# Vector-engine slot-reuse waits for the product buffer `z` shared by the second and third CIN layers

A Trainium2 kernel in raw Bass, reviewed for correctness before it was run.

## The reference

~~~python
import numpy as np
import jax
import jax.numpy as jnp
def _softmax(x, axis=-1):
    return jax.nn.softmax(x, axis=axis)
def _gelu(x):
    return jax.nn.gelu(x, approximate=True)
def _silu(x):
    return jax.nn.silu(x)
def _sigmoid(x):
    return jax.nn.sigmoid(x)
def _layernorm(x, axis=-1, eps=1e-05):
    m = jnp.mean(x, axis=axis, keepdims=True)
    v = jnp.var(x, axis=axis, keepdims=True)
    return (x - m) / jnp.sqrt(v + eps)
def _scatter_add(tgt, idx, src, axis=0):
    return tgt.at[idx].add(src)
def _segment_sum(src, seg, n):
    return jax.ops.segment_sum(src, seg, n)
kernel_name = 'mk_dlrm_tower_d1_rec_r8_7e53a9'
def setup_inputs(seed: int=0):
    np.random.seed(seed)
    _w = jnp.asarray
    def _rec_inputs():
        import jax
        import jax.numpy as jnp
        _tk = jax.random.key(seed)
        dense_ctx = jax.random.normal(jax.random.fold_in(_tk, 190), (1024, 16), jnp.float32)
        ids = jnp.stack([jax.random.randint(jax.random.fold_in(_tk, 200 + f), (1024,), 0, v, jnp.int32) for f, v in enumerate([1250, 1000, 1000, 12500, 12500, 1250, 1000, 12500, 12500, 1250, 125000, 1000, 1250, 125000, 1250, 125000, 1250, 125000, 125000, 125000, 1000, 1000, 12500, 1000, 1250, 1250, 1000, 12500, 1000, 1000, 125000, 1250])], axis=1)
        tbl_0 = 0.05 * jax.random.normal(jax.random.fold_in(_tk, 500 + 0), (1250, 16), jnp.float32)
        tbl_1 = 0.05 * jax.random.normal(jax.random.fold_in(_tk, 500 + 1), (1000, 16), jnp.float32)
        tbl_2 = 0.05 * jax.random.normal(jax.random.fold_in(_tk, 500 + 2), (1000, 16), jnp.float32)
        tbl_3 = 0.05 * jax.random.normal(jax.random.fold_in(_tk, 500 + 3), (12500, 16), jnp.float32)
        tbl_4 = 0.05 * jax.random.normal(jax.random.fold_in(_tk, 500 + 4), (12500, 16), jnp.float32)
        tbl_5 = 0.05 * jax.random.normal(jax.random.fold_in(_tk, 500 + 5), (1250, 16), jnp.float32)
        tbl_6 = 0.05 * jax.random.normal(jax.random.fold_in(_tk, 500 + 6), (1000, 16), jnp.float32)
        tbl_7 = 0.05 * jax.random.normal(jax.random.fold_in(_tk, 500 + 7), (12500, 16), jnp.float32)
        tbl_8 = 0.05 * jax.random.normal(jax.random.fold_in(_tk, 500 + 8), (12500, 16), jnp.float32)
        tbl_9 = 0.05 * jax.random.normal(jax.random.fold_in(_tk, 500 + 9), (1250, 16), jnp.float32)
        tbl_10 = 0.05 * jax.random.normal(jax.random.fold_in(_tk, 500 + 10), (125000, 16), jnp.float32)
        tbl_11 = 0.05 * jax.random.normal(jax.random.fold_in(_tk, 500 + 11), (1000, 16), jnp.float32)
        tbl_12 = 0.05 * jax.random.normal(jax.random.fold_in(_tk, 500 + 12), (1250, 16), jnp.float32)
        tbl_13 = 0.05 * jax.random.normal(jax.random.fold_in(_tk, 500 + 13), (125000, 16), jnp.float32)
        tbl_14 = 0.05 * jax.random.normal(jax.random.fold_in(_tk, 500 + 14), (1250, 16), jnp.float32)
        tbl_15 = 0.05 * jax.random.normal(jax.random.fold_in(_tk, 500 + 15), (125000, 16), jnp.float32)
        tbl_16 = 0.05 * jax.random.normal(jax.random.fold_in(_tk, 500 + 16), (1250, 16), jnp.float32)
        tbl_17 = 0.05 * jax.random.normal(jax.random.fold_in(_tk, 500 + 17), (125000, 16), jnp.float32)
        tbl_18 = 0.05 * jax.random.normal(jax.random.fold_in(_tk, 500 + 18), (125000, 16), jnp.float32)
        tbl_19 = 0.05 * jax.random.normal(jax.random.fold_in(_tk, 500 + 19), (125000, 16), jnp.float32)
        tbl_20 = 0.05 * jax.random.normal(jax.random.fold_in(_tk, 500 + 20), (1000, 16), jnp.float32)
        tbl_21 = 0.05 * jax.random.normal(jax.random.fold_in(_tk, 500 + 21), (1000, 16), jnp.float32)
        tbl_22 = 0.05 * jax.random.normal(jax.random.fold_in(_tk, 500 + 22), (12500, 16), jnp.float32)
        tbl_23 = 0.05 * jax.random.normal(jax.random.fold_in(_tk, 500 + 23), (1000, 16), jnp.float32)
        tbl_24 = 0.05 * jax.random.normal(jax.random.fold_in(_tk, 500 + 24), (1250, 16), jnp.float32)
        tbl_25 = 0.05 * jax.random.normal(jax.random.fold_in(_tk, 500 + 25), (1250, 16), jnp.float32)
        tbl_26 = 0.05 * jax.random.normal(jax.random.fold_in(_tk, 500 + 26), (1000, 16), jnp.float32)
        tbl_27 = 0.05 * jax.random.normal(jax.random.fold_in(_tk, 500 + 27), (12500, 16), jnp.float32)
        tbl_28 = 0.05 * jax.random.normal(jax.random.fold_in(_tk, 500 + 28), (1000, 16), jnp.float32)
        tbl_29 = 0.05 * jax.random.normal(jax.random.fold_in(_tk, 500 + 29), (1000, 16), jnp.float32)
        tbl_30 = 0.05 * jax.random.normal(jax.random.fold_in(_tk, 500 + 30), (125000, 16), jnp.float32)
        tbl_31 = 0.05 * jax.random.normal(jax.random.fold_in(_tk, 500 + 31), (1250, 16), jnp.float32)
        _rk = jax.random.fold_in(_tk, 7)
        W_top1 = 0.0693375 * jax.random.normal(jax.random.fold_in(_tk, 801), (208, 512), jnp.float32)
        W_top2 = 0.0441942 * jax.random.normal(jax.random.fold_in(_tk, 802), (512, 256), jnp.float32)
        W_top3 = 0.0625 * jax.random.normal(jax.random.fold_in(_tk, 803), (256, 1), jnp.float32)
        b_top1 = jnp.zeros((512,), jnp.float32)
        b_top2 = jnp.zeros((256,), jnp.float32)
        return (dense_ctx, ids, tbl_0, tbl_1, tbl_2, tbl_3, tbl_4, tbl_5, tbl_6, tbl_7, tbl_8, tbl_9, tbl_10, tbl_11, tbl_12, tbl_13, tbl_14, tbl_15, tbl_16, tbl_17, tbl_18, tbl_19, tbl_20, tbl_21, tbl_22, tbl_23, tbl_24, tbl_25, tbl_26, tbl_27, tbl_28, tbl_29, tbl_30, tbl_31, W_top1, b_top1, W_top2, b_top2, W_top3)
    dense_ctx, ids, tbl_0, tbl_1, tbl_2, tbl_3, tbl_4, tbl_5, tbl_6, tbl_7, tbl_8, tbl_9, tbl_10, tbl_11, tbl_12, tbl_13, tbl_14, tbl_15, tbl_16, tbl_17, tbl_18, tbl_19, tbl_20, tbl_21, tbl_22, tbl_23, tbl_24, tbl_25, tbl_26, tbl_27, tbl_28, tbl_29, tbl_30, tbl_31, W_top1, b_top1, W_top2, b_top2, W_top3 = _rec_inputs()
    def _L0_rec_setup():
        import jax, jax.numpy as jnp
        import numpy as np
        B, M, D = (2048, 32, 16)
        LAYERS = [64, 64, 64]
        key = jax.random.key(seed)
        ks = jax.random.split(key, 4)
        inp = {'embeddings': jax.random.normal(ks[0], (B, M, D), dtype=jnp.float32)}
        hk_1 = M
        for i, hk in enumerate(LAYERS):
            scale = (2.0 / (M * hk_1 + hk)) ** 0.5
            inp[f'W{i}'] = jax.random.normal(ks[i + 1], (M, hk_1, hk), dtype=jnp.float32) * scale
            hk_1 = hk
        return inp
    _L0_rec_all = _L0_rec_setup()
    _L0_rec_in = {k: v for k, v in _L0_rec_all.items() if k in ('W0', 'W1', 'W2')}
    del _L0_rec_all
    return {'dense_ctx': dense_ctx, 'ids': ids, 'tbl_0': tbl_0, 'tbl_1': tbl_1, 'tbl_2': tbl_2, 'tbl_3': tbl_3, 'tbl_4': tbl_4, 'tbl_5': tbl_5, 'tbl_6': tbl_6, 'tbl_7': tbl_7, 'tbl_8': tbl_8, 'tbl_9': tbl_9, 'tbl_10': tbl_10, 'tbl_11': tbl_11, 'tbl_12': tbl_12, 'tbl_13': tbl_13, 'tbl_14': tbl_14, 'tbl_15': tbl_15, 'tbl_16': tbl_16, 'tbl_17': tbl_17, 'tbl_18': tbl_18, 'tbl_19': tbl_19, 'tbl_20': tbl_20, 'tbl_21': tbl_21, 'tbl_22': tbl_22, 'tbl_23': tbl_23, 'tbl_24': tbl_24, 'tbl_25': tbl_25, 'tbl_26': tbl_26, 'tbl_27': tbl_27, 'tbl_28': tbl_28, 'tbl_29': tbl_29, 'tbl_30': tbl_30, 'tbl_31': tbl_31, 'W_top1': W_top1, 'b_top1': b_top1, 'W_top2': W_top2, 'b_top2': b_top2, 'W_top3': W_top3, 'L0_rec_W0': _L0_rec_in['W0'], 'L0_rec_W1': _L0_rec_in['W1'], 'L0_rec_W2': _L0_rec_in['W2']}
def reference(dense_ctx, ids, tbl_0, tbl_1, tbl_2, tbl_3, tbl_4, tbl_5, tbl_6, tbl_7, tbl_8, tbl_9, tbl_10, tbl_11, tbl_12, tbl_13, tbl_14, tbl_15, tbl_16, tbl_17, tbl_18, tbl_19, tbl_20, tbl_21, tbl_22, tbl_23, tbl_24, tbl_25, tbl_26, tbl_27, tbl_28, tbl_29, tbl_30, tbl_31, W_top1, b_top1, W_top2, b_top2, W_top3, L0_rec_W0, L0_rec_W1, L0_rec_W2):
    import jax
    import jax.numpy as jnp
    def _L0_rec_ref(embeddings, W0, W1, W2):
        import jax, jax.numpy as jnp
        import numpy as np
        B, M, D = (2048, 32, 16)
        LAYERS = [64, 64, 64]
        x0 = embeddings
        xk = x0
        outs = []
        for W in (W0, W1, W2):
            xk = jax.nn.relu(jnp.einsum('bmd,bhd,mhk->bkd', x0, xk, W))
            outs.append(jnp.sum(xk, axis=2))
        return jnp.concatenate(outs, axis=1)
    e = jnp.stack([tbl_0[ids[:, 0]], tbl_1[ids[:, 1]], tbl_2[ids[:, 2]], tbl_3[ids[:, 3]], tbl_4[ids[:, 4]], tbl_5[ids[:, 5]], tbl_6[ids[:, 6]], tbl_7[ids[:, 7]], tbl_8[ids[:, 8]], tbl_9[ids[:, 9]], tbl_10[ids[:, 10]], tbl_11[ids[:, 11]], tbl_12[ids[:, 12]], tbl_13[ids[:, 13]], tbl_14[ids[:, 14]], tbl_15[ids[:, 15]], tbl_16[ids[:, 16]], tbl_17[ids[:, 17]], tbl_18[ids[:, 18]], tbl_19[ids[:, 19]], tbl_20[ids[:, 20]], tbl_21[ids[:, 21]], tbl_22[ids[:, 22]], tbl_23[ids[:, 23]], tbl_24[ids[:, 24]], tbl_25[ids[:, 25]], tbl_26[ids[:, 26]], tbl_27[ids[:, 27]], tbl_28[ids[:, 28]], tbl_29[ids[:, 29]], tbl_30[ids[:, 30]], tbl_31[ids[:, 31]]], axis=1)
    z = _L0_rec_ref(e, L0_rec_W0, L0_rec_W1, L0_rec_W2)
    z = z.reshape(z.shape[0], -1)
    h = jnp.concatenate([z, dense_ctx], axis=1)
    h = jnp.maximum(h @ W_top1 + b_top1, 0.0)
    h = jnp.maximum(h @ W_top2 + b_top2, 0.0)
    y = h @ W_top3
    return y
_drawn_inputs = setup_inputs
def setup_inputs(seed=0):
    import zlib
    import numpy as np
    out = dict(_drawn_inputs(seed))
    spreads = {'b_top1': (0.0, 2.0), 'b_top2': (0.0, 0.8)}
    factors = {'tbl_0': 8.0,
     'tbl_1': 8.0,
     'tbl_2': 8.0,
     'tbl_3': 8.0,
     'tbl_4': 8.0,
     'tbl_5': 8.0,
     'tbl_6': 8.0,
     'tbl_7': 8.0,
     'tbl_8': 8.0,
     'tbl_9': 8.0,
     'tbl_10': 8.0,
     'tbl_11': 8.0,
     'tbl_12': 8.0,
     'tbl_13': 8.0,
     'tbl_14': 8.0,
     'tbl_15': 8.0,
     'tbl_16': 8.0,
     'tbl_17': 8.0,
     'tbl_18': 8.0,
     'tbl_19': 8.0,
     'tbl_20': 8.0,
     'tbl_21': 8.0,
     'tbl_22': 8.0,
     'tbl_23': 8.0,
     'tbl_24': 8.0,
     'tbl_25': 8.0,
     'tbl_26': 8.0,
     'tbl_27': 8.0,
     'tbl_28': 8.0,
     'tbl_29': 8.0,
     'tbl_30': 8.0,
     'tbl_31': 8.0,
     'L0_rec_W0': 3.631,
     'L0_rec_W1': 8.0,
     'L0_rec_W2': 8.0,
     'dense_ctx': 7.422}
    for name, (base, spread) in spreads.items():
        noise = np.random.default_rng([zlib.crc32(name.encode()), seed]).standard_normal(out[name].shape)
        drawn = base * np.exp(spread * noise) if base else spread * noise
        out[name] = jnp.asarray(drawn.astype(out[name].dtype))
    for name, factor in factors.items():
        out[name] = (out[name] * factor).astype(out[name].dtype)
    return out
~~~

## The kernel before

This version failed with a data race:

~~~text
RaceCondition: Single-core race (core 0)
WRITE(z) without proper synchronization with prior op READ(z) which is PE instruction #37, but this WRITE is only synchronized with PE instructions through #36.
Prior Instruction I-2489 :  PE Matmult wait:S[z2_ready]>=1 out=[dt.float32@acc0_set:[[512, 64], [1, 256]]] in=[dt.float32@z_set:[[8192, 128], [1, 256]], dt.float32@w1_sb_set:[[1024, 128], [1, 64]]] start_tensor_calc=True stop_tensor_calc=False tile_size=(128, 64) tile_position=(0, 0) 
Current Instruction I-2075 : DVE TensorTensor wait:S[xk2_ready]>=3 out=[dt.float32@z_set:[[8192, 128], [1, 2048]]] in=[dt.float32@xb_set+4096:[[16384, 128], [1, 2048]], dt.float32@xk2_set:[[1024, 128], [0, 4], [1, 512]]] op=AluOpType.mult  update:S[z2_ready]++1
~~~

~~~python
from contextlib import ExitStack
import numpy as np
import concourse.bass as bass
from concourse import mybir
F32 = mybir.dt.float32
I32 = mybir.dt.int32
ALU = mybir.AluOpType
ACT = mybir.ActivationFunctionType
BATCH, FIELDS, DIM, HID = 1024, 32, 16, 64
P128 = 128
QUAD = 32
TILES = BATCH // P128
DPP = 4
PPT = DIM // DPP
PAIRS = TILES * PPT
COLS = DPP * P128
CHUNK = COLS // 2
ROT = P128 // FIELDS
L1_FULL = FIELDS // 2 // ROT
L1_TILES = L1_FULL + 1
WHEEL = FIELDS + FIELDS // 2
MT = FIELDS // 4
GROUP = 4
GROUPS = 2 * MT // GROUP
TPC = FIELDS // PPT
TOP1, TOP2 = 512, 256
M1, M2 = TOP1 // P128, TOP2 // P128
HALF = BATCH // 2
def build_program(nc, dense_t, ids, tables, w0_fwd, w0_bwd, w1_cin, w2_cin,
                  w_top1_z, w_top1_dense, b_top1, w_top2, b_top2, w_top3, y_out):
    ctx = ExitStack()
    with ctx:
        def sb(name, shape, dt=F32):
            return ctx.enter_context(nc.sbuf_tensor(name, shape, dt))
        def pb(name, shape):
            return ctx.enter_context(nc.psum_tensor(name, shape, F32))
        def sem(name):
            return ctx.enter_context(nc.semaphore(name))
        ids_sb = sb("ids_sb", [P128, FIELDS], I32)
        rows = sb("rows", [P128, FIELDS, DIM])
        rows4 = sb("rows4", [P128, DIM, 4, FIELDS])
        ident = sb("ident", [P128, P128])
        x4 = sb("x4", [P128, 2, COLS])
        rot = sb("rot", [P128, 2, L1_TILES, COLS])
        z1 = sb("z1", [P128, 2, L1_TILES, COLS])
        xb = sb("xb", [P128, PPT, MT, COLS])
        z = sb("z", [P128, GROUPS, GROUP, COLS])
        r = [sb(f"r{n}", [P128, PPT, CHUNK]) for n in (1, 2, 3)]
        zacc = [sb(f"zacc{n}", [P128, CHUNK]) for n in (1, 2, 3)]
        zsum = [sb(f"zsum{n}", [P128, BATCH]) for n in (1, 2, 3)]
        w0_sb = sb("w0_sb", [P128, L1_TILES, HID])
        w0b_sb = sb("w0b_sb", [P128, L1_FULL, HID])
        w1_sb = sb("w1_sb", [P128, 2 * MT, HID])
        w2_sb = sb("w2_sb", [P128, 2 * MT, HID])
        wt1_sb = sb("wt1_sb", [P128, 3, TOP1])
        wt1d_sb = sb("wt1d_sb", [DIM, TOP1])
        wt2_sb = sb("wt2_sb", [P128, M1, TOP2])
        wt3_sb = sb("wt3_sb", [P128, M2])
        bt1_sb = sb("bt1_sb", [P128, M1])
        bt2_sb = sb("bt2_sb", [P128, M2])
        dense_sb = sb("dense_sb", [DIM, BATCH])
        h1 = xb[:, 0, :, :].rearrange("p (h m) n -> p h m n", h=2)
        h2 = xb[:, 1, 0:2 * M2, :].rearrange("p (h m) n -> p h m n", h=2)
        y_sb = xb[0:1, 2, 0:2, :].rearrange("p h n -> p (h n)")
        wheel = nc.dram_tensor("wheel", (2, WHEEL, COLS), F32, kind="Internal").ap()
        xk = [pb(f"xk{n}", [P128, 2, COLS]) for n in (2, 3)]
        acc = [pb(f"acc{n}", [P128, COLS]) for n in range(2)]
        turned = pb("turned", [P128, COLS])
        tower = pb("tower", [P128, COLS])
        h1_ps = [xk[0][:, 0, :], xk[0][:, 1, :], xk[1][:, 0, :], xk[1][:, 1, :]]
        h2_ps = [acc[0][:, :], acc[1][:, :]]
        y_ps = [turned[0:1, :], tower[0:1, :]]
        ids_loaded = [sem(f"ids_loaded{c}") for c in range(PPT)]
        gathered = [sem(f"gathered{c}") for c in range(PPT)]
        gather_let_go = sem("gather_let_go")
        ident_zero, ident_ready = sem("ident_zero"), sem("ident_ready")
        cin_w_loaded = [sem("w0_loaded"), sem("w1_loaded"), sem("w2_loaded")]
        w0_ready = sem("w0_ready")
        tower_loaded = sem("tower_loaded")
        rows_spread = sem("rows_spread")
        pair_turned = sem("pair_turned")
        x4_ready = sem("x4_ready")
        wheel_stored = [sem(f"wheel_stored{s}") for s in range(2)]
        rot_loaded = [sem(f"rot_loaded{s}") for s in range(2)]
        xb_loaded = [sem(f"xb_loaded{s}") for s in range(PPT)]
        z1_ready = sem("z1_ready")
        l1_done = sem("l1_done")
        z_ready = [sem("z2_ready"), sem("z3_ready")]
        z_used = [sem("z2_used"), sem("z3_used")]
        r_ready = [sem(f"r{n}_ready") for n in (1, 2, 3)]
        xk_ready = [sem("xk2_ready"), sem("xk3_ready")]
        summed = [sem(f"summed{n}") for n in (1, 2, 3)]
        h1_done, h1_ready = sem("h1_done"), sem("h1_ready")
        h2_done, h2_ready = sem("h2_done"), sem("h2_ready")
        y_done, y_ready, y_stored = sem("y_done"), sem("y_ready"), sem("y_stored")
        def wait(eng, s, value):
            if not isinstance(value, int) or value > 0:
                eng.wait_ge(s, value)
        def in_range(t):
            return not isinstance(t, int) or 0 <= t < PAIRS
        def steps(eng, step, last):
            for tile in range(2):
                for j in range(PPT):
                    step(tile, j)
            with eng.Fori(2, last + 1) as tile:
                for j in range(PPT):
                    step(tile, j)
            for tile in range(last + 1, TILES + 2):
                for j in range(PPT):
                    step(tile, j)
        block = ctx.enter_context(nc.Block())
        @block.sync
        def _(sp):
            def load_ids(tile, c):
                sp.dma_start(ids_sb[:, TPC * c:TPC * (c + 1)],
                             ids[bass.ts(tile, P128), TPC * c:TPC * (c + 1)]).then_inc(ids_loaded[c], 16)
            for c in range(PPT):
                load_ids(0, c)
            sp.dma_start(w0_sb[:, 0:L1_FULL, :], w0_fwd[:, 0:L1_FULL, :]).then_inc(cin_w_loaded[0], 16)
            sp.dma_start(w0_sb[0:FIELDS, L1_FULL, :], w0_fwd[0:FIELDS, L1_FULL, :]).then_inc(cin_w_loaded[0], 16)
            sp.dma_start(w0b_sb[:, :, :], w0_bwd).then_inc(cin_w_loaded[0], 16)
            sp.dma_start(w1_sb[:, :, :], w1_cin).then_inc(cin_w_loaded[1], 16)
            sp.dma_start(w2_sb[:, :, :], w2_cin).then_inc(cin_w_loaded[2], 16)
            for dst, src in ((wt1_sb[:, :, :], w_top1_z), (wt1d_sb[:, :], w_top1_dense), (wt2_sb[:, :, :], w_top2),
                             (wt3_sb[:, :], w_top3), (bt1_sb[:, :], b_top1), (bt2_sb[:, :], b_top2),
                             (dense_sb[:, :], dense_t)):
                sp.dma_start(dst, src).then_inc(tower_loaded, 16)
            def step(tile, j):
                t = PPT * tile + j
                if in_range(t):
                    sp.wait_ge(x4_ready, t + 1)
                    wait(sp, z1_ready, 2 * (t - 2) + 2)
                    sp.dma_start(wheel[j % 2], x4[0:WHEEL, j % 2, :]).then_inc(wheel_stored[j % 2], 16)
                u = t - 1
                if in_range(u):
                    s, slot = (j - 1) % PPT, (j - 1) % 2
                    wait(sp, z_ready[1], GROUPS * (u - 4) + GROUPS)
                    for v in range(MT):
                        row = FIELDS * (v % 4) + 4 * v
                        sp.dma_start(xb[:, s, v, :],
                                     x4[row:row + 4, slot, :].unsqueeze(1).broadcast_to([4, QUAD, COLS]))\
                            .then_inc(xb_loaded[s], 16)
                if in_range(t):
                    slot = j % 2
                    sp.wait_ge(wheel_stored[slot], 16 * (2 * tile + j // 2 + 1))
                    for k in range(L1_FULL):
                        src = wheel[slot, ROT * k:, :]
                        src = bass.AP(src.tensor, src.offset, [[COLS, ROT], [COLS, FIELDS], [1, COLS]])
                        sp.dma_start(rot[:, slot, k, :], src).then_inc(rot_loaded[slot], 16)
                    sp.dma_start(rot[0:FIELDS, slot, L1_FULL, :], wheel[slot, ROT * L1_FULL:, :])\
                        .then_inc(rot_loaded[slot], 16)
                c = (j + 2) % PPT
                nxt = tile + (1 if j < 2 else 2)
                if not isinstance(nxt, int) or nxt < TILES:
                    sp.wait_ge(gathered[c], 16 * TPC * nxt)
                    load_ids(nxt, c)
            for c in range(2):
                sp.wait_ge(gathered[c], 16 * TPC)
                load_ids(1, c)
            steps(sp, step, TILES - 3)
            sp.wait_ge(y_ready, 2)
            sp.dma_start(y_out, y_sb).then_inc(y_stored, 16)
            sp.wait_ge(y_stored, 16)
        @block.gpsimd
        def _(pool):
            def gather(tile, c):
                pool.wait_ge(ids_loaded[c], 16 * (tile + 1))
                wait(pool, rows_spread, tile)
                pool.sem_inc(gather_let_go, 1)
                for n in range(TPC * c, TPC * (c + 1)):
                    pool.indirect_dma_start(
                        out=rows[:, n, :], out_offset=None, in_=tables[n],
                        in_offset=bass.IndirectOffsetOnAxis(ap=ids_sb[:, n:n + 1], axis=0),
                    ).then_inc(gathered[c], 16)
            def dim_sum(n, tile, jj):
                if jj == 0:
                    return
                pool.wait_ge(r_ready[n], PPT * tile + jj + 1)
                wait(pool, summed[n], 4 * tile + jj - 1)
                first = r[n][:, 0, :] if jj == 1 else zacc[n][:, :]
                pool.tensor_tensor(zacc[n][:, :], first, r[n][:, jj, :], ALU.add).then_inc(summed[n], 1)
                if jj == PPT - 1:
                    pool.wait_ge(summed[n], 4 * tile + jj)
                    pool.tensor_tensor(zsum[n][:, bass.ts(tile, P128)], zacc[n][:, 0:P128],
                                       zacc[n][:, P128:CHUNK], ALU.add).then_inc(summed[n], 1)
            for c in range(PPT):
                gather(0, c)
            pool.memset(ident[:, :], 0.0).then_inc(ident_zero, 1)
            pool.wait_ge(ident_zero, 1)
            pool.affine_select(out=ident[:, :], in_=ident[:, :], compare_op=ALU.not_equal, fill=1.0, base=0,
                               pattern=[[-1, P128]], channel_multiplier=1).then_inc(ident_ready, 1)
            def step(tile, j):
                t = PPT * tile + j - 1
                if in_range(t):
                    slot = (j - 1) % 2
                    pool.wait_ge(rot_loaded[slot], 16 * L1_TILES * (2 * tile + (j - 1) // 2 + 1))
                    pool.wait_ge(x4_ready, t + 1)
                    wait(pool, l1_done, t - 1)
                    pool.tensor_tensor(z1[:, slot, 0:L1_FULL, :],
                                       x4[:, slot, :].unsqueeze(1).broadcast_to([P128, L1_FULL, COLS]),
                                       rot[:, slot, 0:L1_FULL, :], ALU.mult).then_inc(z1_ready, 1)
                    pool.tensor_tensor(z1[0:FIELDS, slot, L1_FULL, :], x4[0:FIELDS, slot, :],
                                       rot[0:FIELDS, slot, L1_FULL, :], ALU.mult).then_inc(z1_ready, 1)
                if not isinstance(tile, int) or tile + 1 < TILES:
                    gather(tile + 1, j)
                for n in range(3):
                    lag = 4 + n
                    i, jj = tile + (j - lag) // PPT, (j - lag) % PPT
                    if not isinstance(i, int) or 0 <= i < TILES:
                        dim_sum(n, i, jj)
            steps(pool, step, TILES - 2)
        @block.scalar
        def _(act):
            def spread_rows(tile):
                for c in range(PPT):
                    act.wait_ge(gathered[c], 16 * TPC * (tile + 1))
                wait(act, pair_turned, PPT * tile)
                src = rows[:, :, :].rearrange("p m d -> p d m").unsqueeze(2).broadcast_to([P128, DIM, 4, FIELDS])
                nc.scalar.activation(rows4[:, :, :, :], src, ACT.Copy).then_inc(rows_spread, 1)
            def relu(n, t, tile, jj, done, done_at, bank):
                act.wait_ge(done, done_at)
                wait(act, summed[n], 4 * (tile - 1) + max(jj, 1))
                nc.scalar.activation(r[n][:, jj, :], acc[bank][:, 0:CHUNK], ACT.Relu).then_inc(r_ready[n], 1)
            def spread(n, t, jj):
                act.wait_ge(r_ready[n], t + 1)
                wait(act, z_ready[n], GROUPS * t)
                for u in range(2):
                    for c in range(2):
                        cols = slice(CHUNK * c, CHUNK * (c + 1))
                        if u == 0:
                            for q in (0, 2):
                                last = nc.scalar.activation(
                                    xk[n][QUAD * q:QUAD * (q + 2), u, cols], r[n][HID * c:HID * (c + 1), jj, :], ACT.Copy)
                        else:
                            for q in range(4):
                                k0 = HID * c + QUAD * ((q + u) % 2)
                                last = nc.scalar.activation(
                                    xk[n][QUAD * q:QUAD * (q + 1), u, cols], r[n][k0:k0 + QUAD, jj, :], ACT.Copy)
                    last.then_inc(xk_ready[n], 1)
            spread_rows(0)
            def step(tile, j):
                p = PPT * tile + j
                t = p - 2
                if in_range(t):
                    relu(0, t, tile + (j - 2) // PPT, (j - 2) % PPT, l1_done, t + 1, (3 * j) % 2)
                if in_range(p):
                    slot = j % 2
                    act.wait_ge(pair_turned, p + 1)
                    wait(act, z1_ready, 2 * (p - 2) + 2)
                    wait(act, rot_loaded[slot], 16 * L1_TILES * (2 * tile + j // 2))
                    back = (j - 2) % PPT
                    wait(act, xb_loaded[back], 16 * MT * (tile + (1 if j >= 2 else 0)))
                    nc.scalar.activation(x4[:, slot, :], turned[:, :], ACT.Copy).then_inc(x4_ready, 1)
                if in_range(t):
                    spread(0, t, (j - 2) % PPT)
                t = p - 3
                if in_range(t):
                    relu(1, t, tile + (j - 3) // PPT, (j - 3) % PPT, z_used[0], GROUPS * (t + 1), (3 * j + 1) % 2)
                    spread(1, t, (j - 3) % PPT)
                if j == PPT - 1 and (not isinstance(tile, int) or tile + 1 < TILES):
                    spread_rows(tile + 1)
                t = p - 4
                if in_range(t):
                    relu(2, t, tile - 1, j, z_used[1], GROUPS * (t + 1), (3 * j + 2) % 2)
            steps(act, step, TILES - 2)
            act.wait_ge(tower_loaded, 16 * 7)
            for half in range(2):
                for m in range(M1):
                    act.wait_ge(h1_done, M1 * half + m + 1)
                    nc.scalar.activation(h1[:, half, m, :], h1_ps[m], ACT.Relu, bias=bt1_sb[:, m:m + 1])\
                        .then_inc(h1_ready, 1)
            for half in range(2):
                for m in range(M2):
                    act.wait_ge(h2_done, M2 * half + m + 1)
                    nc.scalar.activation(h2[:, half, m, :], h2_ps[m], ACT.Relu, bias=bt2_sb[:, m:m + 1])\
                        .then_inc(h2_ready, 1)
            for half in range(2):
                act.wait_ge(y_done, half + 1)
                nc.scalar.activation(y_sb[:, HALF * half:HALF * (half + 1)], y_ps[half], ACT.Copy).then_inc(y_ready, 1)
        @block.vector
        def _(dve):
            dve.wait_ge(cin_w_loaded[0], 48)
            for lo, hi, a in ((QUAD, 2 * QUAD, 0), (2 * QUAD, P128, 0), (0, P128, 1)):
                b = L1_FULL if a else 1
                nc.vector.tensor_tensor(w0_sb[lo:hi, a:b, :], w0_sb[lo:hi, a:b, :], w0b_sb[lo:hi, a:b, :],
                                        ALU.add).then_inc(w0_ready, 1)
            def products(n, t, s, tile_s):
                dve.wait_ge(xb_loaded[s], 16 * MT * (tile_s + 1))
                for g in range(GROUPS):
                    u, v0 = g // 2, GROUP * (g % 2)
                    if g % 2 == 0:
                        dve.wait_ge(xk_ready[n], 2 * t + u + 1)
                    if n == 0:
                        wait(dve, z_used[1], GROUPS * (t - 2) + g + 1)
                    elif not (isinstance(t, int) and t == PAIRS - 1):
                        dve.wait_ge(z_used[0], GROUPS * (t + 1) + g + 1)
                    else:
                        dve.wait_ge(z_used[1], GROUPS * (t - 1) + g + 1)
                    nc.vector.tensor_tensor(z[:, g, :, :], xb[:, s, v0:v0 + GROUP, :],
                                            xk[n][:, u, :].unsqueeze(1).broadcast_to([P128, GROUP, COLS]),
                                            ALU.mult).then_inc(z_ready[n], 1)
            def step(tile, j):
                t = PPT * tile + j - 3
                if in_range(t):
                    products(0, t, (j - 3) % PPT, tile + (j - 3) // PPT)
                t = PPT * tile + j - 4
                if in_range(t):
                    products(1, t, j, tile - 1)
            steps(dve, step, TILES - 1)
        @block.tensor
        def _(pe):
            pe.wait_ge(ident_ready, 1)
            def layer1(t, slot, bank):
                pe.wait_ge(z1_ready, 2 * t + 2)
                wait(pe, r_ready[1], t - 1)
                for k in range(L1_TILES):
                    rows_k = P128 if k < L1_FULL else FIELDS
                    for c in range(2):
                        last = nc.tensor.matmul(acc[bank][HID * c:HID * (c + 1), 0:CHUNK], w0_sb[0:rows_k, k, :],
                                                z1[0:rows_k, slot, k, CHUNK * c:CHUNK * (c + 1)],
                                                start=k == 0, stop=k == L1_TILES - 1)
                last.then_inc(l1_done, 1)
            def layer(n, t, w, bank):
                for g in range(GROUPS):
                    pe.wait_ge(z_ready[n], GROUPS * t + g + 1)
                    for v in range(GROUP):
                        k = GROUP * g + v
                        for c in range(2):
                            last = nc.tensor.matmul(acc[bank][HID * c:HID * (c + 1), 0:CHUNK], w[:, k, :],
                                                    z[:, g, v, CHUNK * c:CHUNK * (c + 1)],
                                                    start=k == 0, stop=k == 2 * MT - 1)
                    last.then_inc(z_used[n], 1)
            def step(tile, j):
                p = PPT * tile + j
                t = p - 2
                if in_range(t):
                    if isinstance(t, int) and t == 0:
                        pe.wait_ge(w0_ready, 3)
                    layer1(t, j % 2, (3 * j) % 2)
                if in_range(p):
                    pe.wait_ge(rows_spread, tile + 1)
                    wait(pe, x4_ready, p)
                    for d in range(DPP):
                        last = nc.tensor.transpose(turned[:, P128 * d:P128 * (d + 1)],
                                                   rows4[:, DPP * j + d, :, :].rearrange("p g m -> p (g m)"), ident[:, :])
                    last.then_inc(pair_turned, 1)
                t = p - 3
                if in_range(t):
                    if isinstance(t, int) and t == 0:
                        pe.wait_ge(cin_w_loaded[1], 16)
                        pe.wait_ge(cin_w_loaded[2], 16)
                    wait(pe, r_ready[2], t - 1)
                    layer(0, t, w1_sb, (3 * j + 1) % 2)
                t = p - 4
                if in_range(t):
                    pe.wait_ge(r_ready[0], t + 3 if not isinstance(t, int) else min(t + 3, PAIRS))
                    if isinstance(t, int) and t == PAIRS - 1:
                        pe.wait_ge(r_ready[2], t)
                    layer(1, t, w2_sb, (3 * j + 2) % 2)
            steps(pe, step, TILES - 1)
            pe.wait_ge(tower_loaded, 16 * 7)
            for half in range(2):
                cols = slice(HALF * half, HALF * (half + 1))
                for n in range(3):
                    pe.wait_ge(summed[n], 4 * (TILES // 2) * (half + 1))
                for m in range(M1):
                    if half == 0:
                        pe.wait_ge(z_ready[m // 2], GROUPS * PAIRS)
                    else:
                        pe.wait_ge(h1_ready, m + 1)
                    ms = slice(P128 * m, P128 * (m + 1))
                    nc.tensor.matmul(h1_ps[m], wt1d_sb[:, ms], dense_sb[:, cols], start=True, stop=False)
                    for n in range(3):
                        last = nc.tensor.matmul(h1_ps[m], wt1_sb[:, n, ms], zsum[n][:, cols], start=False, stop=n == 2)
                    last.then_inc(h1_done, 1)
            for half in range(2):
                for m in range(M2):
                    if half == 0:
                        pe.wait_ge(r_ready[2], PAIRS)
                    else:
                        pe.wait_ge(h2_ready, m + 1)
                    for k in range(M1):
                        pe.wait_ge(h1_ready, M1 * half + k + 1)
                        last = nc.tensor.matmul(h2_ps[m], wt2_sb[:, k, P128 * m:P128 * (m + 1)], h1[:, half, k, :],
                                                start=k == 0, stop=k == M1 - 1)
                    last.then_inc(h2_done, 1)
            pe.wait_ge(x4_ready, PAIRS)
            for half in range(2):
                for k in range(M2):
                    pe.wait_ge(h2_ready, M2 * half + k + 1)
                    last = nc.tensor.matmul(y_ps[half], wt3_sb[:, k:k + 1], h2[:, half, k, :], start=k == 0, stop=k == M2 - 1)
                last.then_inc(y_done, 1)
def rotated(w):
    m = np.arange(FIELDS)[None, :, None]
    s = np.arange(ROT)[:, None, None] + ROT * np.arange(L1_TILES)[None, None, :]
    other = (m + s) % FIELDS
    fwd = w[m, other].reshape(P128, L1_TILES, HID)
    bwd = w[other, m].reshape(P128, L1_TILES, HID)[:, :L1_FULL]
    return np.ascontiguousarray(fwd), np.ascontiguousarray(bwd)
def interleaved(w):
    q = np.arange(4)[:, None, None, None]
    hh = np.arange(QUAD)[None, :, None, None]
    u = np.arange(2)[None, None, :, None]
    v = np.arange(MT)[None, None, None, :]
    out = w[4 * v + q, QUAD * ((q + u) % 2) + hh]
    return np.ascontiguousarray(out.reshape(P128, 2 * MT, HID))
def kernel(**inputs):
    import concourse.bacc as bacc
    from concourse.bass_utils import run_bass_kernel_spmd
    a = {k: np.asarray(v) for k, v in inputs.items()}
    w0_fwd, w0_bwd = rotated(a["L0_rec_W0"])
    z_rows = a["W_top1"][0:3 * HID].reshape(3, HID, TOP1).transpose(1, 0, 2)
    arrays = {
        "dense_t": np.ascontiguousarray(a["dense_ctx"].T),
        "ids": a["ids"],
        "w0_fwd": w0_fwd, "w0_bwd": w0_bwd,
        "w1_cin": interleaved(a["L0_rec_W1"]), "w2_cin": interleaved(a["L0_rec_W2"]),
        "w_top1_z": np.ascontiguousarray(np.concatenate([z_rows, z_rows], axis=0)),
        "w_top1_dense": np.ascontiguousarray(a["W_top1"][3 * HID:]),
        "b_top1": np.ascontiguousarray(a["b_top1"].reshape(M1, P128).T),
        "w_top2": np.ascontiguousarray(a["W_top2"].reshape(M1, P128, TOP2).transpose(1, 0, 2)),
        "b_top2": np.ascontiguousarray(a["b_top2"].reshape(M2, P128).T),
        "w_top3": np.ascontiguousarray(a["W_top3"].reshape(M2, P128).T),
    }
    for n in range(FIELDS):
        arrays[f"tbl_{n}"] = a[f"tbl_{n}"]
    nc = bacc.Bacc("TRN2", target_bir_lowering=False, num_devices=1)
    aps = {k: nc.dram_tensor(k, v.shape, mybir.dt.from_np(v.dtype), kind="ExternalInput").ap()
           for k, v in arrays.items()}
    y = nc.dram_tensor("y", (1, BATCH), F32, kind="ExternalOutput").ap()
    build_program(nc, aps["dense_t"], aps["ids"], [aps[f"tbl_{n}"] for n in range(FIELDS)],
                  aps["w0_fwd"], aps["w0_bwd"], aps["w1_cin"], aps["w2_cin"], aps["w_top1_z"],
                  aps["w_top1_dense"], aps["b_top1"], aps["w_top2"], aps["b_top2"], aps["w_top3"], y)
    result = run_bass_kernel_spmd(nc, [arrays], core_ids=[0])
    return result.results[0]["y"].reshape(BATCH, 1)
~~~

## The change

The vector engine writes the products of layers 2 and 3 into one four-group buffer `z`, and the tensor engine consumes it group by group. The change gives the second pair of layer 2 its own wait on `z_used[0]`, because that pair overwrites groups last read by layer 2's first pair rather than by layer 3. All later pairs keep the steady-state rule, in which each group waits for the matmuls that last read it. The start of the pipeline should then be ordered like its middle and end.

~~~diff
--- before.py
+++ after.py
@@ -289,9 +289,11 @@
                 for g in range(GROUPS):
                     u, v0 = g // 2, GROUP * (g % 2)
                     if g % 2 == 0:
                         dve.wait_ge(xk_ready[n], 2 * t + u + 1)
-                    if n == 0:
+                    if n == 0 and isinstance(t, int) and t == 1:
+                        dve.wait_ge(z_used[0], g + 1)
+                    elif n == 0:
                         wait(dve, z_used[1], GROUPS * (t - 2) + g + 1)
                     elif not (isinstance(t, int) and t == PAIRS - 1):
                         dve.wait_ge(z_used[0], GROUPS * (t + 1) + g + 1)
                     else:
~~~

## The check

The check is the build for the chip, then a run in the instruction-level simulator with its race detector on. The run must end, and the outputs must be finite and agree with the reference within bounds. The ways it can end:

A. it passes
B. a data race: two accesses to the same memory (SBUF, PSUM or DRAM) that nothing orders, a PSUM bank conflict among them
C. a semaphore race: a wait that different increments can meet, or an increment or clear that is not ordered with a wait and can change what the wait sees
D. deadlock or hang: instructions wait on each other for ever, whether the build finds the cycle, the simulator stops, or the run times out
E. NaN or inf turns up in an output or on the way
F. wrong values: finite, but they differ from the reference by more than the check allows
G. a read of memory that was never written or still holds another tile's data, or an access out of bounds
H. the build refuses the kernel: no space, an operand or instruction that the hardware rules do not allow, or a check of the builder such as low-precision accumulation
I. the chip stops the program with an error

## The review, before the run

**Product buffer `z` (the changed area).** The vector engine runs P0 (layer 2) at `p-3` and P1 (layer 3) at `p-4`. The write order is therefore P0(0), P0(1), P1(0), P0(2), P1(1), …, P0(31), P1(30), P1(31). Each writer of group g must wait for the reader of the entry before it.
- P0(0): the buffer is fresh. The wait value is 4·(−2)+g+1 ≤ −4, so it is skipped.
- P0(1): the old formula gave 4·(−1)+g+1 ≤ 0, so there was no wait. That is the reported race. Now `dve.wait_ge(z_used[0], g + 1)` is met by the last matmul of group g of pair 0.
- P1(t), t<31: `GROUPS * (t + 1) + g + 1` on `z_used[0]` is layer 2's pair t+1. Correct.
- P0(t), t≥2: `GROUPS * (t - 2) + g + 1` on `z_used[1]` is layer 3's pair t−2. Correct.
- P1(31): `GROUPS * (t - 1)` on `z_used[1]` is layer 3's pair 30. Correct.

The special case needs an integer t. Pair 1 falls at tile 1, j=0, which `steps` unrolls before `Fori(2, …)`, so the branch is taken. P1(31) falls in the integer tail at tile 8.

**Deadlock from the new wait.** Pair 0's matmuls need `z_ready[0]` 1..4 from P0(0), `z1_ready`, `x4_ready` ≥ 3 and the weights. None of these depends on P0(1). In steady state, every wait at step p points to an earlier step or to earlier work in the same step. For example, `relu(0, p-2)` needs `summed[0]` from Pool step p−1 at the latest.

**`acc` banks.** Uses alternate through (3j), (3j+1), (3j+2) mod 2.
- Layer 1 waits for `r_ready[1]` ≥ t−1, layer 2 for `r_ready[2]` ≥ t−1, and layer 3 for `r_ready[0]` ≥ t+3. Each names the relu two uses back.
- At the start, layer 2 pair 0 reuses bank 0 after layer 1 pair 0 with no explicit wait. `z_ready[0]` covers it through `xk_ready` and `relu(0,0)`.
- At the tail, layer 3 pair 30 reuses layer 2 pair 30's bank. `z_ready[1]` covers it through `spread(1,30)`, which follows `relu(1,30)`.

**`xk` banks.** ScalarE waits for `z_ready[n]` ≥ 4t before rewriting. VectorE waits for `xk_ready[n]` ≥ 2t+u+1. The two u halves are separate banks.

**`x4`, `wheel`, `rot`, `z1`, `xb`.**
- `x4[slot]` is rewritten only after `z1_ready`, `rot_loaded` (80 per pair) and `xb_loaded` (128 per pair) for p−2.
- `wheel` and `rot` reuse is covered by `z1_ready` ≥ 2(t−2)+2, since Pool had waited for the rot loads.
- `z1` reuse waits for `l1_done` ≥ t−1.
- `xb[s]` reuse waits for all of P1(u−4).

**`rows`, `rows4`, `ids_sb`.** Ordered by `rows_spread`, `pair_turned` and `gathered`. The last `nxt` is 7, so eight tiles are loaded.

**`r`, `zacc`, `zsum`.** `summed` rises by 4 per tile. The relu wait `4 * (tile - 1) + max(jj, 1)` matches the add that consumed that column block.

**Semaphores with several DMAs.** Each wait is for a whole batch, and the next batch on that semaphore is issued only after a dependency on the previous one. No partial mixture can meet a wait.

**Tower.** The `xk` banks are reused after `z_ready` ≥ 128, `acc` after `r_ready[2]` ≥ 32, and `turned` after `x4_ready` ≥ 32. `h1`, `h2` and `y_sb` overlay `xb`, but PE's layer 3 pair 31 already waited for the final products. The second half waits for `h1_ready` and `h2_ready` before overwriting PSUM.

**Space, layout, numerics.** PSUM uses exactly 8 banks. SBUF is about 209,000 bytes per partition, within the roughly 208 KiB that the Trainium skill's "SBUF — State Buffer" page leaves usable. The rotated weights count shift 0 once, shifts 1–15 both ways, and shift 16 over all 32 rows. The `interleaved` order matches the spread. Unloaded rows of `w0_sb[:, 4]` are never read. All arithmetic is fp32.

**Least trusted place:** the pipeline drain and tower overlays. The earlier run stopped long before them, and several bank reuses there hold only transitively.

Chances: A 89%, B 4%, C 1%, D 2%, E 0.5%, F 2%, G 0.5%, H 0.5%, I 0.5%.
Forecast: A

## The result

The version passed the check.

## Why

**The reported race.** The second access in the message carries `wait:S[xk2_ready]>=3` and reads `xb_set+4096`. In `products` that wait is `2 * t + u + 1` with t=1 and u=0, and one `xb` slot is MT·COLS = 4096 elements, so s=1. It is layer 2's pair 1 writing group 0 of `z`. The old wait was `GROUPS * (t - 2) + g + 1` = −3, and `wait` skips values that are not positive.

The PE numbers agree. Steps 0 and 1 issue 4 transposes each. Steps 2 and 3 issue 10 matmuls of `layer1` and 4 transposes each. That is 36, and the next instruction is the first matmul of `layer(0, 0)`, #37. VectorE's latest knowledge of PE came through `spread(0, 1)`, which follows the `x4` copy that waits for `pair_turned` ≥ 4, the end of #36.

**The new wait.** `dve.wait_ge(z_used[0], g + 1)` names the last matmul of group g in `layer(0, 0)`, because `last.then_inc(z_used[n], 1)` stands after the eight matmuls of a group. The branch needs an integer t. Pair 1 falls at tile 1, j=0, which `steps` unrolls before `Fori(2, last + 1)`.

- Waiting for g in place of g+1 would leave group 0 without a wait and bring the same race back (not run).
- Testing `t <= 1` would also catch pair 0. VectorE's wait stands before its first product, and PE's `pe.wait_ge(z_ready[n], GROUPS * t + g + 1)` stands before the matmuls that raise `z_used[0]`. VectorE would then wait for matmuls that wait for its own product, which is a deadlock (not run).

**The other writers of `z`.** From t=2 on, layer 2's pair t follows layer 3's pair t−2, and the unchanged line waits for `z_used[1]`. Using `z_used[0]` there would cover only layer 2's pair t−1, which PE reads earlier than layer 3's pair t−2, so it would race (not run). Layer 3's pair t follows layer 2's pair t+1, hence `GROUPS * (t + 1) + g + 1`. Pair 31 of layer 3 has no such pair, and its branch waits for layer 3's pair 30.

**No cycle from the new wait.** `layer(0, 0)` stands in PE step 3. It needs the products of pair 0, which VectorE issues in its step 3. The new wait stands in VectorE step 4, and nothing before PE's `z_used[0]` = 4 needs pair 1's products.

**Accumulator banks.** Three uses per step alternate over two banks. Away from the two ends each waits for the relu two uses back: `r_ready[1]` ≥ t−1 for layer 1, `r_ready[2]` ≥ t−1 for layer 2, `r_ready[0]` ≥ t+3 for layer 3. At pairs 0 and 1 of layer 2 the wait is skipped, and `z_ready[0]` covers the bank through `spread(0, t)` after `relu(0, t)`. At pairs 30 and 31 of layer 3, `min(t + 3, PAIRS)` no longer names the bank's last reader. `z_ready[1]` does so indirectly, through `spread(1, t)` after `relu(1, t)`.

**Space.** The SBUF tensors sum to 208,800 bytes per partition, under the roughly 208 KiB that are usable. The build accepted them.

**What is not settled.** The earlier message stops at pair 1, so it says nothing about later code. The passing run shows the whole set of waits suffices under the detector. The earlier run lacked the new wait and raced; no run leaves out any of the others, so which of those are needed is argued from the code alone.

## On a chip

The pass comes from the simulator, and no chip run is shown. The Trainium skill's "DMA: Bandwidth & Descriptors" warns that two DMAs in flight on one semaphore can satisfy a wait early on silicon; by the code, each shared semaphore here is waited on for its whole batch before the next batch is issued, so that case should not arise. Real engine and DMA timing, and speed, stay open.

## The review in hindsight

The forecast was right. The deciding step was to list the real order of writes into `z`, "P0(0), P0(1), P1(0), P0(2), P1(1), …", and to match each entry with the reader before it. That list shows pair 1 of layer 2 is the only layer 2 pair with a predecessor outside the formula, so one special case is enough. The review also confirmed that t is an integer where the branch is taken, and that pair 0's matmuls need nothing from P0(1), which closes the deadlock question.

It took the reported race to be P0(1) from the formula alone. The message would have confirmed it: `xk2_ready>=3`, the offset 4096 in `xb`, and 36 PE instructions before `layer(0, 0)`.

Its least trusted place, the drain and the tower overlays, was reasonable: the earlier run had not reached them, and some bank reuses there rest on a chain through other semaphores. Those chains held in the run.

## What to carry to other kernels

When two producers share one buffer, write out the actual order of writes, prologue and drain included, and check that each write waits for every reader of the data it overwrites. With a helper such as `wait`, which skips values that are not positive, a steady-state formula whose value goes non-positive at the start is silently no wait, so ask whether that trip really finds a fresh buffer. After adding a boundary wait, check that its branch is reached with integer indices and that the awaited work does not depend on the waiter.
